# A change to a kernel

A Trainium2 kernel in raw Bass. Each change is traced through the code before it is run; then its result is given, and at the end why.

## The inputs

The reference program's inputs, by name, type and shape:

~~~text
L0_attn_u: float32 [4, 1024, 256]
L0_attn_in_w: float32 [256, 768]
L0_attn_in_b: float32 [768]
L0_attn_short_w: float32 [768, 3]
L0_attn_short_b: float32 [768]
L0_attn_mlp_w1: float32 [3, 64]
L0_attn_mlp_b1: float32 [64]
L0_attn_mlp_w2: float32 [64, 64]
L0_attn_mlp_b2: float32 [64]
L0_attn_mlp_w3: float32 [64, 64]
L0_attn_mlp_b3: float32 [64]
L0_attn_mlp_wo: float32 [64, 256]
L0_attn_freq: float32 [1, 64]
L0_attn_filt_bias: float32 [256]
L0_attn_out_w: float32 [256, 256]
L0_attn_out_b: float32 [256]
L0_ffn_w1: float32 [1024, 256]
L0_ffn_b1: float32 [1024]
L0_ffn_w2: float32 [256, 1024]
L0_ffn_b2: float32 [256]
L0_c: float32 [4, 256]
L0_wmod: float32 [256, 1536]
L1_attn_Wq: float32 [256, 1024]
L1_attn_Wk: float32 [256, 256]
L1_attn_Wv: float32 [256, 256]
L1_attn_Wo: float32 [1024, 256]
L1_ffn_Wr: float32 [256, 8]
L1_ffn_br: float32 [8]
L1_ffn_W1: float32 [8, 256, 256]
L1_ffn_b1: float32 [8, 256]
L1_ffn_W2: float32 [8, 256, 256]
L1_ffn_b2: float32 [8, 256]
L1_c: float32 [4, 256]
L1_wmod: float32 [256, 1536]
~~~

## The kernel

This version passes the check below. Parts that the changes do not touch are left out, as marked.

~~~python
from contextlib import ExitStack
import numpy as np
import concourse.bass as bass
from concourse import mybir
F32 = mybir.dt.float32
F32R = mybir.dt.float32r
U32 = mybir.dt.uint32
ALU = mybir.AluOpType
ACT = mybir.ActivationFunctionType
AX = mybir.AxisListType.X
P = 128
B, L, D = 4, 1024, 256
NT = L // P
ND = D // P
HALF = 512
NHALF = L // HALF
EPS = 1e-5
S = 256
# ... lines 19 to 28 left out
HEADS, KV, HD = 16, 4, 64
GQ = HEADS // KV
QCOL, KCOL, VCOL = 0, HEADS * HD, (HEADS + KV) * HD
QKV = (HEADS + 2 * KV) * HD
TURNS = 4 + 2 * (KV - 1)
SCALE = HD ** -0.5
MASKED = -1e30
QRING = 3
PRING = 5
FRING = 3
BLOCKS = tuple((0, j) for j in range(4)) + tuple((1, j) for j in range(8))
NBLK = len(BLOCKS)
LAG = 4
AHEAD = 4
TURN_AT = 6
DVE_LOW = BLOCKS[4:9]
POOL_LOW = tuple(b for b in BLOCKS if b not in DVE_LOW)
PROJECT_AT = {(3, 4): 6, (4, 4): 7, (7, 4): 8, (8, 4): 9}
HIGH_AT = {(0, 4): 4, (1, 2): 5, (3, 9): 6, (4, 9): 7, (7, 9): 8, (8, 9): 9}
LOW_AT = {(0, 6): 4, (1, 5): 5, (3, 11): 6, (4, 11): 7, (7, 11): 8, (8, 11): 9}
STORE_LATE = {0: 4, 1: 5}
COL_BANK = (2, 3, 2, 3, 2, 3, 4, 2, 3, 4, 2, 3)
TURN_BANK = 5
STORE_FIRST = {4: 6, 5: 7, 8: 8, 9: 9}
def row_bank(u, i):
    if i >= 4:
        return 4 + 2 * (i % 2)
    return ((4, 6, 5, 7) if u == 1 else (6, 7, 5, 6))[i]
def rows_at(u, n):
    if u == 0 and n < 4:
        rows = [(1, 2 * n), (1, 2 * n + 1)]
    elif n < 4:
        rows = [(u + 1, AHEAD + n)]
    else:
        rows = [(u + 2, n - 8)] if n >= 8 else []
    return [(w, i) for w, i in rows if w < HEADS]
EXPERTS, TOPK = 8, 2
E_ORDER = (4, 2, 5, 3, 0, 1)
VBANK = (0, 3, 0, 3)
LN_FFN, LN_ATT, LN_MOE, LN_NEXT = range(4)
SCALED_BY_ACT = ((LN_FFN, 0), (LN_ATT, 0), (LN_ATT, 1))
NLOADED = 10
EACH = {"re_done": 4, "pv_done": 192, "tap_done": 12, "vrow_done": 4, "re_copied": 4, "hT_done": 16,
        "gelu_done": 16, "rope_hi": 10, "v_copied": 4, "rest_stored0": 32, "next_loaded": 48, "rest_stored1": 32,
        "q_loaded1": 160, "q2_loaded1": 128, "nmr_done": 16, "exp_done": 192, "o_done": 32, "egelu_done": 8,
        "mod_picked": 2, "conv_done": 6, "vx_done": 2, "y_dve": 7, "prod_done": 3, "re_read": 2, "yv_done": 4,
# ... lines 75 to 81 stand in the diff
        "k_loaded0": 48, "w1_loaded0": 16, "w1_loaded1": 16, "expert_loaded0": 48, "expert_loaded1": 48,
        "x_next_loaded": 16, "l0_loaded": 112}
SETUP = -1
MADE = {"mod_picked": 1, "var_done": 2, "rstd_done": 2, "hrow_done": 8, "hT_done": 4, "h_lo_done": 4}
PI_DOWN = 3.1415925
TWO_PI_HI = 6.28125
TWO_PI_LO = float(2 * np.pi - 6.28125)
ROUND = float(1.5 * 2 ** 23)
def shape_constants():
    n = np.arange(2 * S)[:, None]
    f = np.arange(S)[None, :] + 0.5
    ang = np.pi * ((n * (2 * f)) % (4 * S)) / (2 * S) * 1.0
    fwd = np.concatenate([np.cos(ang), np.sin(ang)], axis=1)
    fwd = fwd.reshape(2, ST, P, 2 * S).transpose(2, 0, 1, 3)
    inv = np.concatenate([np.sin(ang[S:]), -np.cos(ang[S:]), np.cos(ang[S:]) + np.sin(ang[S:])], axis=1).T / S
    inv = inv.reshape(3 * ST, P, S).transpose(1, 0, 2)
    t = np.linspace(0.0, 1.0, L, dtype=np.float32)[:, None]
    tr = np.linspace(0.0, L - 1.0, L, dtype=np.float32)[:, None]
    w = (2.0 * np.pi * tr / L).astype(np.float32)
    fr = np.float32(0.0001)
    z = np.concatenate([t, np.cos(fr * w), -np.sin(fr * w)], axis=-1)
    deltas = np.linspace(np.log(0.01) / 1.5, np.log(0.01) / 0.3, D, dtype=np.float32)[None, :]
    decay = np.exp(-t * np.abs(deltas)).reshape(NT, P, D).transpose(1, 0, 2)
    inv_freq = np.float32(1.0) / np.float32(10000.0) ** (np.arange(0, HD, 2, dtype=np.float32) / np.float32(HD))
    freqs = np.arange(L, dtype=np.float32)[:, None] * inv_freq[None, :]
    emb = np.concatenate([freqs, freqs], axis=-1)
    cos, sin = np.cos(emb)[:, 0::2], np.sin(emb)[:, 0::2]
    rope = np.tile(np.stack([cos.T, sin.T], axis=1), (P // (HD // 2), 1, 1))
    c = lambda a: np.ascontiguousarray(a, dtype=np.float32)
    return {"fwd": c(fwd), "inv": c(inv), "zT": c(z.T), "decay": c(decay), "rope": c(rope)}
def adaln_hyena_binffn_gqa_moe(nc, d, out, gate_scratch, kf_scratch, q_scratch, k_scratch, inverse_scratch, scratch):
    es = ExitStack()
    with es:
        def sb(name, shape, dt=F32, stack=es):
            return stack.enter_context(nc.sbuf_tensor(name, shape, dt))
        def sem(name):
            return es.enter_context(nc.semaphore(name))
        x = sb("x", [P, NT, D])
        identr = sb("identr", [P, P], F32R)
        ident = identr[:, :].bitcast(F32)
        wqkv = sb("wqkv", [P, 2, ND, QKV], F32R)
        wo = sb("wo", [P, HEADS * HD // P, D])
        rope = sb("rope", [P, 2, L])
        mrow = sb("mrow", [P, L])
        wr = sb("wr", [P, 2, ND, EXPERTS], F32R)
# ... lines 127 to 204 left out
        with ExitStack() as a:
            with ExitStack() as a3:
# ... lines 207 to 210 left out
                k2 = sb("k2", [HD + 1, 2, L], F32R, a3)
# ... lines 212 to 236 left out
            n = k if k < 4 else 1 if k == 4 else 2 + k % 2
            return oT[:, 2 * n:2 * n + 2, :].rearrange("p a n -> p (a n)").rearrange("p (k n) -> p k n", n=HALF)
        def split_of(k):
            if k < 2:
                return psplit[:, 2 * k:2 * k + 2, :, :]
            elif k != 3:
                whole = hrow[:, :, :].rearrange("p t n -> p (t n)").rearrange("p (x n) -> p x n", x=4)
            else:
                whole = work[:, :, :]
            return whole.bitcast(F32R).rearrange("p (a e) n -> p a e n", a=2)
        def flat_split(k):
            return split_of(k).rearrange("p a e n -> p (a e) n").bitcast(F32)
        osum = work[0:HD + 1, :, :].rearrange("p (u c) n -> p u (c n)", u=2)
        def full(n):
            r = n % FRING
            return pT[:, r, :] if r < FRING - 1 else mix[:, 4:6, :].rearrange("p k n -> p (k n)")
        def vfull(t):
            return pT[:, t // 2, :] if t < 4 else oT[:, 0, (t - 4) * D:(t - 2) * D]
        def stored_at(k):
            if k in (0, 2):
                return k_scratch[:, :, k // 2 * HALF:(k // 2 + 1) * HALF]
            h, g = (k // 2, 0) if k < 4 else (k % 2, k // 2 - 1)
            return q_scratch[g % 2, :, :, h * HALF:(h + 1) * HALF]
        def store_rest(dma, eng, k):
            eng.wait_ge(*at("rope_lo", k + 1))
            r = 32 if k % 2 == 0 else HD
            dma(stored_at(k)[r:P], flat_split(k)[r:P]).then_inc(s[f"rest_stored{k // 2}"], 16)
        def load_next(dma, h):
            cols = slice(h * HALF, (h + 1) * HALF)
            one = flat_split(2 * h + 1)[32:HD]
            for half in (0, HD):
                dma(qhh[half:half + HD, 1, cols].bitcast(F32), one[:, 0:2])\
                    .then_inc(q_loaded(1)[0] if h else s["next_loaded"], 16)
            dma(q2[0:HD, 1, cols].bitcast(F32), one[:, 2:4])\
                .then_inc(q2_loaded(1)[0] if h else s["next_loaded"], 16)
        ps = es.enter_context(nc.psum_tensor("ps", [P, 8, HALF], F32))
        weights_stored = sem("weights_stored")
        stored = sem("stored")
        names = ["loaded", "loaded_filter", "loaded_first", "loaded_layers", "loaded_c", "loaded_windows", "loaded_mod0", "loaded_mod1", "loaded_in", "loaded_qkv", "loaded_w1", "loaded_w2", "loaded_rows", "const_made", "filter_angle",
                 "filter_sine", "kern_done", "kf_copied", "kf_mixed", "re_done", "re_copied", "re_read", "abs_done", "silu_done", "gate_rows", "gate_stored",
                 "mod_picked", "x_loaded", "x_next_loaded", "gates_loaded", "gates_mixed", "var_moe", "rstd_moe", "first_hi", "first_lo", "var_next", "rstd_next", "var_done",
                 "rstd_done", "hrow_done", "hT_done", "bias_added", "out_scaled", "tap_made", "tap_done", "edge_done", "conv_done", "vx_done",
                 "vrow_done", "prod_done", "y_dve", "y_pool", "yv_done", "gelu_done", "g_lo_done", "h_lo_done",
                 "w1_split", "sgn_done", "raw_used", "qkv_split", "loaded_late", "l0_loaded", "rope_a", "rope_done", "rope_done_dve", "rope_hi",
                 "rope_lo", "rest_stored0", "rest_stored1", "rope_stored0", "rope_stored1", "first_rows0", "first_rows1", "first_cols", "next_loaded",
# ... lines 282 to 288 stand in the diff
        for n in names:
            s[n] = sem(n)
        ready = [sem(f"ready{i}") for i in range(8)]
        freed = [sem(f"freed{i}") for i in range(8)]
        now = {"batch": SETUP}
        def at(name, n):
            if now["batch"] == SETUP:
                return s[name], n
            return s[name], n + MADE.get(name, 0) + now["batch"] * EACH.get(name, 0)
        def m_loaded(u):
            return at(f"m_loaded{u % 2}", 16 * (u // 2 + 1))
        def q_loaded(u):
            return at(f"q_loaded{u % QRING}", 32 * (u // QRING + (u % QRING > 0)))
        def q2_loaded(u):
            return at(f"q2_loaded{u % 2}", 16 * (u // 2 + u % 2))
        def k_loaded(g):
            return at(f"k_loaded{g % 2}", 48 * (g // 2 + g % 2))
        def low_made(n):
            u, (c, j) = n // NBLK, BLOCKS[n % NBLK]
            if (c, j) in POOL_LOW:
                return at("low_pool", len(POOL_LOW) * u + POOL_LOW.index((c, j)) + 1)
            return at("low_dve", len(DVE_LOW) * u + DVE_LOW.index((c, j)) + 1)
        def spectrum_read(j):
            if j == 1:
                return at("prod_done", NB - 1)
            if j == 2:
                return at("re_read", 2)
            return at("y_dve", NB + 1 if j == 0 else NB + 3)
        def copy_read(j):
            if j == 0:
                return at("y_dve", 1)
            if j == 1:
                return at("prod_done", 1)
            return at("re_read", 1)
        def rope_stored(k):
            return at(f"rope_stored{k % 2}", 16 * (k // 2 - 1))
        def rope_sum(k):
            return at("rope_done_dve", 1) if k == 3 else at("rope_done", k + 1 if k < 3 else k)
        class Banks:
            def __init__(self):
                self.reset()
            def reset(self):
                self.low, self.batch = 0, 0
                self.at, self.uses, self.frees, self.owner, self.chunk = 0, [0] * 8, [0] * 8, [None] * 8, {}
            def take(self, pe, key, n=1, until=None, at=None, counted=True):
                if at is None:
                    while self.at % n:
                        self.at += 1
                    b = self.low + self.at % (8 - self.low)
# ... lines 338 to 367 left out
        def _(pe):
# ... lines 369 to 461 left out
            for h in range(NHALF):
                normed(0, h)
            for m in range(1, NB):
                kernel_spectrum(m)
            def h_ready(k, h):
                pe.wait_ge(*at("h_lo_done", (k * NHALF + h + 1) * ND))
            def project(k, col, banks=(None, None)):
                for e in range(2):
                    b = bk.take(pe, ("rope", k, e), until=at("rope_a", 2 * k + e + 1),
                                at=banks[e])
                    h, c = k % 2 if k >= 4 else k // 2, col + e * P
                    split_mm(ps[:, b, :], lambda a, q: wqkv[:, a, q, c:c + P],
                             lambda a, q: hT[:, a, q, h * HALF:(h + 1) * HALF], ND).then_inc(ready[b], 1)
            def project_values(h):
                for t in range(4 * h, 4 * h + 4, 2):
                    b = bk.take(pe, ("v", t), until=at("v_copied", t // 2 + 1))
                    for u in range(2):
                        i = split_mm(ps[:, b, u * KV * HD:(u + 1) * KV * HD],
                                     lambda a, q: hT[:, a, q, (t + u) * P:(t + u + 1) * P],
                                     lambda a, q: wqkv[:, a, q, VCOL:QKV], ND)
                    i.then_inc(ready[b], 1)
            def score_rows(u, i):
                g, r, n = u // GQ, u % QRING, (i + 1) * P
                b = bk.take(pe, ("rows", u, i), 1 if n <= HALF else 2, at=row_bank(u, i) if u else None)
                if u == 0 and i % 4 == 0:
                    pe.wait_ge(*at(f"first_rows{i // 4}", 16 * 4))
                elif u and i == 0:
                    if u == 1:
                        pe.wait_ge(*at("next_loaded", 16 * 3))
                    pe.wait_ge(*q_loaded(u))
                    if u % GQ == 0:
                        pe.wait_ge(*k_loaded(g))
                for c in range(0, n, HALF):
                    e = min(n, c + HALF)
                    q = mm(ps[:, b + c // HALF, 0:e - c], qhh[:, r, i * P:(i + 1) * P], khl[:, g % 2, c:e],
                           start=True, stop=True)
                q.then_inc(ready[b], 1)
            def turn_maxima(u):
                b = bk.take(pe, ("nm", u), until=at("nmr_done", u + 1), at=TURN_BANK if u else None)
                pe.wait_ge(*at("nm_done", u + 1))
                tr(ps[0:NT, b, 0:P], nm[:, u % 2, :], ident[:, :]).then_inc(ready[b], 1)
            def columns(u, c, j):
                lo, hi = max(c * HALF, j * P), (c + 1) * HALF
                b = bk.take(pe, ("cols", u, c, j), until=at("exp_done", NBLK * u + 4 * c + j + 1),
# ... lines 506 to 511 stand in the diff
                    pe.wait_ge(*m_loaded(u))
                return b, lo, hi
            def score_high(u, c, j, b, lo, hi):
                g, r = u // GQ, u % QRING
                mm(ps[:, b, 0:hi - lo], khl[:, g % 2, j * P:(j + 1) * P], qhh[:, r, lo:hi], start=True, stop=False)
            def score_low(u, c, j, b, lo, hi):
                g, diagonal = u // GQ, j * P >= c * HALF
                i = mm(ps[:, b, 0:hi - lo], k2[:, g % 2, j * P:(j + 1) * P], q2[:, u % 2, lo:hi], start=False,
                       stop=not diagonal)
                if not diagonal:
                    i.then_inc(ready[b], 1)
            def score_mask(u, c, j, b, lo, hi):
                if j * P >= c * HALF:
                    if u == c == j == 0:
                        pe.wait_ge(*at("causal_made", 1))
                    mm(ps[:, b, 0:P], identr[:, :], causal[:, :], start=False, stop=True).then_inc(ready[b], 1)
            def value(u, c, j, part):
                g, n = u // GQ, NBLK * u + 4 * c + j
                lo, hi = max(c * HALF, j * P), (c + 1) * HALF
                if part == 0:
                    if j == 0:
                        bk.take(pe, ("pv", u, c), until=at("o_done", NHALF * u + c + 1), at=c, counted=False)
                        if u == c == 0:
                            pe.wait_ge(*at("v_done", NT // 2))
                    pe.wait_ge(*at("exp_done", n + 1))
                o = ps[0:HD + 1, c, lo - c * HALF:HALF]
                high, low = psplit[:, n % PRING, 0, 0:hi - lo], psplit[:, n % PRING, 1, 0:hi - lo]
                if part == 0:
                    mm(o, vhi[:, g, j, :], high, start=j == 0, stop=False)
                elif part == 1:
                    mm(o, vlo[:, g, j, :], high, start=False, stop=False)
                else:
                    pe.wait_ge(*low_made(n))
                    mm(o, vhi[:, g, j, :], low, start=False, stop=j == 4 * c + 3).then_inc(s["pv_done"], 1)
            def values(u, c, j):
                for part in range(3):
                    value(u, c, j, part)
            def slot(u, n):
                cols = BLOCKS[n] + columns(u, *BLOCKS[n])
                late = NBLK * u + n >= LAG
                old = (u if n >= LAG else u - 1,) + BLOCKS[n - LAG]
                narrow = late and cols[4] - cols[3] == P
                def rows():
                    for w, i in rows_at(u, n):
                        score_rows(w, i)
# ... lines 557 to 650 left out
            for bi in range(B):
                begin(bi)
                pe.wait_ge(*at("h_lo_done", 0))
# ... lines 654 to 680 left out
                for t in range(0, NT, 2):
                    b = bk.take(pe, ("ffn2", t))
                    for u in range(2):
                        if u == 0 and t % 4 == 0:
                            pe.wait_ge(*at("g_lo_done", NH1 * (t // 4 + 1)))
                        if (t, u) == (NT - 2, 1):
                            normed(LN_ATT, 0)
# ... lines 688 to 691 left out
                h_ready(LN_ATT, 0)
                project(0, KCOL)
                project(1, QCOL)
                normed(LN_ATT, 1)
                project_values(0)
                h_ready(LN_ATT, 1)
# ... lines 698 to 701 left out
                bk.low = 2
# ... lines 703 to 731 left out
                bk.low = 0
# ... lines 733 to 757 left out
        def _(act):
# ... lines 759 to 788 left out
            def normed(k, h, mod):
                for dt in range(ND):
                    n = (k * NHALF + h) * ND + dt
                    b = bk.wait(act, ("ln", k, h, dt))
                    if n >= 2:
                        act.wait_ge(*at("h_lo_done", n - 1))
# ... lines 795 to 809 left out
            def high(k):
                act.wait_ge(*rope_sum(k))
                if k == 4:
                    act.wait_ge(*at("rest_stored1", 16 * 2))
                    act.wait_ge(*at("first_rows1", 16 * 4))
                    act.wait_ge(*at("first_cols", 16 * 4))
                    act.wait_ge(*q_loaded(1))
                    act.wait_ge(*q2_loaded(1))
                if k >= 5:
                    act.wait_ge(*rope_stored(k - 1))
                A(split_of(k)[:, 0], turned(k)[:, 0:2, :], ACT.Copy).then_inc(s["rope_hi"], 1)
# ... lines 821 to 825 left out
            def exps(u, c, j):
# ... lines 827 to 832 left out
                if n < 2:
                    act.wait_ge(*at("v_done", n + 1))
                if n >= PRING:
                    act.wait_ge(*at("pv_done", n - PRING + 1))
# ... lines 837 to 839 left out
                A(psplit[:, n % PRING, 0, 0:hi - lo], ps[:, b, 0:hi - lo], ACT.Exp, scale=SCALE)\
                    .then_inc(s["exp_done"], 1)
            def summed(u, c):
                act.wait_ge(*at("pv_done", NBLK * u + 8 * c + 4))
                if c == 0 and u >= 2:
                    act.wait_ge(*at("oT_done", u - 1))
                A(osum[:, u % 2, c * HALF:(c + 1) * HALF], ps[0:HD + 1, c, :], ACT.Copy).then_inc(s["o_done"], 1)
            def value_rows(h):
                for t in range(4 * h, 4 * h + 4, 2):
                    b = bk.wait(act, ("v", t))
                    A(vhi[:, :, t:t + 2, 0:HD].rearrange("p g t n -> p t g n"),
                      ps[:, b, :].rearrange("p (t g n) -> p t g n", t=2, g=KV), ACT.Copy)
                    A(vfull(t), ps[:, b, :], ACT.Copy).then_inc(s["v_copied"], 1)
            def gated_rows(dt):
                for h in range(NHALF):
                    b = bk.wait(act, ("vrow", dt, h))
                    A(vrow[:, 4 * h:4 * h + 4, dt * P:(dt + 1) * P],
                      ps[:, b, :].rearrange("p (t n) -> p t n", t=4), ACT.Copy).then_inc(s["vrow_done"], 1)
            for bi in range(B):
                begin(bi)
                act.wait_ge(*at("tap_made", 1))
                for n, e in enumerate(E_ORDER):
                    if n == 5:
                        gated_rows(0)
                    dst = tapped(e)
                    for h in range(NHALF):
                        b = bk.wait(act, ("up", n, h))
                        A(dst[:, h * HALF:(h + 1) * HALF], ps[:, b, :], ACT.Identity, scale=short_w[:, e, 2:3],
                          bias=tap_b[:, e:e + 1]).then_inc(s["tap_done"], 1)
                gated_rows(1)
                for j in range(NB):
                    act.wait_ge(*at("re_done", j + 1))
                    if j:
                        act.wait_ge(*copy_read(j - 1))
                    A(work[:, 3, :], ps[:, VBANK[j], :], ACT.Copy).then_inc(s["re_copied"], 1)
                act.wait_ge(*at("mod_picked", 1))
                act.wait_ge(weights_stored, 16 * 4)
                normalise(LN_FFN, 0)
                normed(LN_FFN, 0, modb[:, 0, 2:4])
                for h in range(NHALF):
                    for n in range(NH1):
                        if (h, n) == (0, FFN_TURN):
                            normed(LN_FFN, 1, modb[:, 0, 2:4])
                        b = bk.wait(act, ("ffn1", h, n))
                        m = h * NH1 + n
                        if m >= 4:
                            act.wait_ge(*at("g_lo_done", m - 3))
                        args = {"scale": alpha1[:, n:n + 1], "bias": ffn_b1[:, n:n + 1]}
                        if m < ACT_HIGH:
                            A(gT[:, 0, n, 0:HALF], ps[:, b, :], ACT.Gelu, **args)
                        A(gfull[:, m % 4, :], ps[:, b, :], ACT.Gelu, **args).then_inc(s["gelu_done"], 1)
                normalise(LN_ATT, 0)
# ... lines 892 to 900 stand in the diff
                act.wait_ge(*at("first_rows1", 16 * 4))
                store_rest(nc.scalar.dma_start, act, 0)
                store_rest(nc.scalar.dma_start, act, 1)
                load_next(nc.scalar.dma_start, 1)
                turn_maxima(0)
                A(rden[:, 0, 0:1], neghalf[:, 0:1], ACT.Exp)
                for u in range(HEADS):
                    for n, (c, j) in enumerate(BLOCKS):
                        exps(u, c, j)
                        if n == LAG and u:
                            summed(u - 1, 1)
                        if n == TURN_AT and u + 1 < HEADS:
                            turn_maxima(u + 1)
                        if n == 8:
                            summed(u, 0)
                        if (u, n) in HIGH_AT:
                            high(HIGH_AT[u, n])
                summed(HEADS - 1, 1)
                b = bk.wait(act, ("first",))
                for dt in range(ND):
                    args = {"bias": modb[:, 1, 2, dt:dt + 1], "scale": modb[:, 1, 3, dt:dt + 1]}
                    A(first_full[:, dt:dt + 1], ps[:, b, dt * P:dt * P + 1], ACT.Identity, **args)
                    q = A(first[:, 0, dt:dt + 1], ps[:, b, dt * P:dt * P + 1], ACT.Identity, **args)
                q.then_inc(s["first_hi"], 1)
                for h in range(NHALF):
                    normed(LN_MOE, h, modb[:, 1, 2:4])
                    for k in range(TOPK):
                        if h == 0:
                            act.wait_ge(*at(f"expert_loaded{k}", 16 * 3))
                        for n in range(ND):
                            b = bk.wait(act, ("moe1", k, h, n))
                            A(geT[:, k * ND + n, h * HALF:(h + 1) * HALF], ps[:, b, :], ACT.Gelu,
                              bias=b1e[:, k, n:n + 1]).then_inc(s["egelu_done"], 1)
                if bi + 1 < B:
                    for h in range(NHALF):
                        normed(LN_NEXT, h, modn)
        @block.vector
        def _(dve):
            begin(SETUP)
            V = nc.vector
            def modulation(layer):
                b = bk.wait(dve, ("modT", layer))
                V.tensor_copy(modT[:, layer, :, :, :].rearrange("p k t b -> p (k t b)"), ps[:, b, 0:4 * ND * B])\
                    .then_inc(freed[b], 1)
                dve.drain()
# ... lines 946 to 999 left out
            for t in range(0, NT, 2):
# ... lines 1001 to 1006 left out
                if t == 0:
                    dve.wait_ge(*at("x_loaded", 16))
# ... lines 1009 to 1028 left out
            def h_low(k, h):
                for dt in range(ND):
# ... lines 1031 to 1033 left out
                    V.tensor_tensor(hT[:, 1, dt, cols], hfull[:, n % 2, :], hT[:, 0, dt, cols].bitcast(F32),
                                    ALU.subtract).then_inc(s["h_lo_done"], 1)
# ... lines 1036 to 1094 left out
            def rotate(k):
                cols = slice(0, HALF) if (k % 2 if k >= 4 else k // 2) == 0 else slice(HALF, L)
                for e in range(2):
                    b = bk.wait(dve, ("rope", k, e))
                    V.tensor_tensor(turned(k)[:, 2 * e:2 * e + 2, :], ps[:, b, :].unsqueeze(1).broadcast_to([P, 2, HALF]),
                                    rope[:, :, cols], ALU.mult).then_inc(s["rope_a"], 1)
# ... lines 1101 to 1106 left out
            def low(k):
                dve.wait_ge(*at("rope_hi", k + 1))
                V.tensor_tensor(split_of(k)[:, 1], turned(k)[:, 0:2, :], split_of(k)[:, 0].bitcast(F32), ALU.subtract)\
                    .then_inc(s["rope_lo"], 1)
# ... lines 1111 to 1119 left out
            def score_low(u, c, j):
                dve.wait_ge(*at("exp_done", NBLK * u + 4 * c + j + 1))
                n, m = NBLK * u + 4 * c + j, HALF - max(0, j * P - c * HALF)
                V.tensor_tensor(psplit[:, n % PRING, 1, 0:m], full(n)[:, 0:m], psplit[:, n % PRING, 0, 0:m].bitcast(F32), ALU.subtract)\
                    .then_inc(s["low_dve"], 1)
            def invert(u):
                dve.wait_ge(*at("sum_loaded", 16 * (u + 1)))
                if u >= 2:
                    dve.wait_ge(*at("inverse_stored", 16 * (u - 1)))
                V.reciprocal(rden[:, u % 2, :], den[:, u % 2, :]).then_inc(s["inverse_done"], 1)
# ... lines 1130 to 1171 left out
            for bi in range(B):
# ... lines 1173 to 1187 left out
                dve.wait_ge(*at("gate_stored", 16))
                multiply(0, 0, Yf[0]).then_inc(s["y_dve"], 1)
                multiply(0, 1, Yf[1]).then_inc(s["y_dve"], 1)
                multiply(1, 1, made[1, 1]).then_inc(s["prod_done"], 1)
                dve.drain()
                V.tensor_tensor(Yf[1], Yf[1], made[1, 1], ALU.add).then_inc(s["y_dve"], 1)
                for i in (2, 3):
                    multiply(0, i, Yf[i]).then_inc(s["y_dve"], 1)
                for i in (2, 3):
                    multiply(1, i, made[1, i]).then_inc(s["prod_done"], 1)
                gate_rows(0)
                multiply(2, 2, made[2, 2]).then_inc(s["re_read"], 1)
                dve.wait_ge(*at("y_pool", 1))
                multiply(2, 3, made[2, 3]).then_inc(s["re_read"], 1)
                dve.drain()
                V.tensor_tensor(Yf[2], Yf[2], made[2, 2], ALU.add).then_inc(s["y_dve"], 1)
                multiply(3, 3, spectrum(3))
                dve.wait_ge(*at("y_pool", 2))
                V.tensor_tensor(Yf[3], Yf[3], made[2, 3], ALU.add)
                dve.drain()
                V.tensor_tensor(Yf[3], Yf[3], spectrum(3), ALU.add).then_inc(s["y_dve"], 1)
                dve.wait_ge(*at("gates_mixed", 1))
                add_to_x("out0", 0, None, bias=1)
                normed(LN_FFN, 0, x)
                gate_rows(1)
                h_low(LN_FFN, 0)
                add_to_x("out0", 1, None, bias=1)
                normed(LN_FFN, 1, x)
                for h in range(NHALF):
                    for n in range(NH1):
                        if (h, n) == (0, FFN_LOW):
                            h_low(LN_FFN, 1)
                        m = h * NH1 + n
                        cols = slice(h * HALF, (h + 1) * HALF)
                        dve.wait_ge(*at("gelu_done", m + 1))
                        if m >= ACT_HIGH:
                            V.tensor_copy(gT[:, 0, n, cols], gfull[:, m % 4, :])
                            dve.drain()
                        V.tensor_tensor(gT[:, 1, n, cols], gfull[:, m % 4, :], gT[:, 0, n, cols].bitcast(F32),
                                        ALU.subtract).then_inc(s["g_lo_done"], 1)
                add_to_x("ffn2", 0, escale[:, 0, :], bias=2)
                normed(LN_ATT, 0, x)
                add_to_x("ffn2", 1, escale[:, 0, :], bias=2, tiles=(4,))
                h_low(LN_ATT, 0)
                add_to_x("ffn2", 1, escale[:, 0, :], bias=2, tiles=(6,))
# ... lines 1233 to 1245 stand in the diff
                rotate(4)
                rotate(5)
                for u in range(HEADS):
                    for n, blk in enumerate(BLOCKS):
                        for w, i in rows_at(u, n):
                            row_maxima(w, i)
                        if n == 4 and u + 1 < HEADS:
                            if u >= 1:
                                dve.wait_ge(*at("nmr_done", u))
                            negate(u + 1)
                        if (u, n) in PROJECT_AT:
                            rotate(PROJECT_AT[u, n])
                        if blk in DVE_LOW:
                            score_low(u, *blk)
                        if n == 5 and u >= 2:
                            scale(u - 2)
                        if n == 9 and u:
                            invert(u - 1)
                        if (u, n) in LOW_AT:
                            low(LOW_AT[u, n])
                scale(HEADS - 2)
                invert(HEADS - 1)
                scale(HEADS - 1)
                add_to_x("out1", 0, gates[:, 2, :], tiles=(0,))
                measure(0)
                add_to_x("out1", 0, gates[:, 2, :], tiles=(2,))
                normalise(0)
                measure(1)
                normalise(1)
                dve.wait_ge(*at("first_hi", 1))
                V.tensor_tensor(first[:, 1, :], first_full[:, :], first[:, 0, :].bitcast(F32), ALU.subtract)\
                    .then_inc(s["first_lo"], 1)
                b = bk.wait(dve, ("router",))
                V.tensor_tensor(score[:, :], ps[0:1, b, 0:EXPERTS], br[:, :], ALU.add).then_inc(freed[b], 1)
                dve.drain()
                V.max(top[:, :], score[:, :])
                dve.drain()
                V.max_index(topi[:, :], top[:, :], score[:, :]).then_inc(s["top_done"], 1)
                add_to_x("out1", 1, gates[:, 2, :], tiles=(4,))
                measure(2)
                h_low(LN_MOE, 0)
                normalise(2)
                split_expert(0)
                split_expert(1)
# ... lines 1290 to 1311 left out
        def _(pool):
            begin(SETUP)
            G = nc.gpsimd
            G.memset(ones[:, :], 1.0)
            G.memset(ident[:, :], 0.0)
            G.memset(mrow[:, :], 0.0)
            G.memset(neghalf[:, :], -0.5)
            pool.drain()
            G.affine_select(out=identr[:, :], in_=ident[:, :], compare_op=ALU.not_equal, fill=1.0, base=0,
                            pattern=[[-1, P]], channel_multiplier=1)
            G.affine_select(out=mrow[:, L - P:L], in_=mrow[:, L - P:L], compare_op=ALU.is_ge, fill=MASKED, base=0,
                            pattern=[[-1, P]], channel_multiplier=1)
            pool.drain().then_inc(s["const_made"], 1)
            def normed(k, h):
                four = slice(4 * h, 4 * h + 4)
                pool.wait_ge(*at("var_done", k * NHALF + h + 1))
                i = G.tensor_tensor(rstd[:, four], var[:, four], neghalf[:, four], ALU.pow)
                if now["batch"] != SETUP and (k, h) in SCALED_BY_ACT:
                    pool.drain()
                    i = G.tensor_tensor(shift[:, four], shift[:, four], rstd[:, four], ALU.mult)
                i.then_inc(s["rstd_done"], 1)
            pool.wait_ge(*at("loaded", 16 * NLOADED))
            G.tensor_tensor(edge[:, :, 1], in_b[:, :], short_w[:, :, 0], ALU.mult)
            G.tensor_tensor(edge[:, :, 0], in_b[:, :], short_w[:, :, 1], ALU.mult)
            G.tensor_tensor(tap_b[:, :], in_b[:, :], short_w[:, :, 2], ALU.mult)
            pool.drain()
            G.tensor_tensor(edge[:, :, 0], edge[:, :, 0], edge[:, :, 1], ALU.add)
            G.tensor_tensor(tap_b[:, :], tap_b[:, :], short_b[:, :], ALU.add)
            pool.drain()
            G.tensor_tensor(tap_b[:, :], tap_b[:, :], edge[:, :, 0], ALU.add)
            pool.drain()
            G.tensor_scalar(edge[:, :, :], edge[:, :, :], -1.0, 0.0, ALU.mult, ALU.add)
# ... lines 1344 to 1346 left out
            def add_bias(h, n):
                for t in range(4 * h, 4 * h + 4, 2):
                    q = G.tensor_tensor(x[:, t:t + 2, :], x[:, t:t + 2, :],
# ... lines 1350 to 1357 left out
            def score_low(u, c, j):
                n, m = NBLK * u + 4 * c + j, HALF - max(0, j * P - c * HALF)
                pool.wait_ge(*at("exp_done", n + 1))
                G.tensor_tensor(psplit[:, n % PRING, 1, 0:m], full(n)[:, 0:m], psplit[:, n % PRING, 0, 0:m].bitcast(F32), ALU.subtract)\
                    .then_inc(s["low_pool"], 1)
            def rotate(k):
                pool.wait_ge(*at("rope_a", 2 * k + 2))
                r = turned(k)
                G.tensor_tensor(r[:, 0, :], r[:, 0, :], r[:, 3, :], ALU.subtract)
                G.tensor_tensor(r[:, 1, :], r[:, 1, :], r[:, 2, :], ALU.add).then_inc(s["rope_done"], 1)
            def value_low(h):
                for t in range(4 * h, 4 * h + 4, 2):
                    pool.wait_ge(*at("v_copied", t // 2 + 1))
                    G.tensor_tensor(vlo[:, :, t:t + 2, 0:HD].rearrange("p g t n -> p t g n"),
                                    vfull(t).rearrange("p (t g n) -> p t g n", t=2, g=KV),
                                    vhi[:, :, t:t + 2, 0:HD].rearrange("p g t n -> p t g n").bitcast(F32),
                                    ALU.subtract).then_inc(s["v_done"], 1)
            for bi in range(B):
                begin(bi)
                pool.drain().then_inc(s["tap_made"], 1)
                for n, e in enumerate(E_ORDER):
                    pool.wait_ge(*at("tap_done", NHALF * n + 1))
                    v = tapped(e)[:, 0:2]
                    G.tensor_tensor(v, v, edge[:, e, :], ALU.add).then_inc(s["edge_done"], 1)
                    if n in (2, 4):
                        pool.wait_ge(*at("conv_done", n))
                        dt = n // 4
                        G.tensor_tensor(vx[:, dt, :], vx[:, dt, :], tapped(ND + dt), ALU.mult).then_inc(s["vx_done"], 1)
                pool.wait_ge(*at("gates_loaded", 16))
                G.tensor_tensor(terms[:, 0, :], rows[:, 0, :], gates[:, 0, :], ALU.mult)
                G.tensor_tensor(terms[:, 1, :], rows[:, 1, :], gates[:, 1, :], ALU.mult)
                G.tensor_tensor(escale[:, 0, :], alpha2[:, :], gates[:, 1, :], ALU.mult)
                G.tensor_scalar(escale[:, 1, :], gates[:, 3, :], 1.0 / TOPK, 0.0, ALU.mult, ALU.add)
                if bi:
                    pool.wait_ge(*at("l0_loaded", 0))
                G.tensor_tensor(out_w[:, :, :], out_w[:, :, :], gates[:, 0, :].unsqueeze(1).broadcast_to([P, ND, D]),
                                ALU.mult).then_inc(s["out_scaled"], 1)
                pool.drain().then_inc(s["gates_mixed"], 1)
                pool.wait_ge(*at("x_loaded", 16))
                for h in range(NHALF):
                    add_bias(h, 0)
                for i in range(2, NB):
                    pool.wait_ge(*at("prod_done", i))
                    pool.wait_ge(*at("y_dve", i + 2))
                    G.tensor_tensor(Yf[i], Yf[i], made[1, i], ALU.add).then_inc(s["y_pool"], 1)
                for h in range(NHALF):
                    normed_then_bias(LN_FFN, h, 1)
                for h in range(NHALF):
                    normed(LN_ATT, h)
                G.memset(causal[:, :].bitcast(F32), 0.0)
                pool.drain()
                G.affine_select(out=causal[:, :], in_=causal[:, :].bitcast(F32), compare_op=ALU.is_ge, fill=MASKED, base=0,
                                pattern=[[1, P]], channel_multiplier=-1).then_inc(s["causal_made"], 1)
# ... lines 1411 to 1424 stand in the diff
                    for n, (c, j) in enumerate(BLOCKS):
                        if (c, j) in POOL_LOW:
                            score_low(u, c, j)
                        if (u, n) in PROJECT_AT:
                            rotate(PROJECT_AT[u, n])
                for c in range(NT // 2):
                    two = slice(2 * c, 2 * c + 2)
                    pool.wait_ge(*at("var_moe", c + 1))
                    G.tensor_tensor(rstd[:, two], var[:, two], neghalf[:, two], ALU.pow).then_inc(s["rstd_moe"], 1)
                if bi + 1 < B:
                    pool.wait_ge(*at("var_next", 1))
                    for h in range(NHALF):
                        four = slice(4 * h, 4 * h + 4)
                        G.tensor_tensor(rstd[:, four], var[:, four], neghalf[:, four], ALU.pow)\
                            .then_inc(s["rstd_next"], 1)
                for k in range(TOPK):
                    pool.wait_ge(*at(f"expert_loaded{k}", 16 * 3))
                G.tensor_tensor(b2e[:, 0, :], b2e[:, 0, :], b2e[:, 1, :], ALU.add)
                pool.drain()
                G.tensor_tensor(terms[:, 2, :], b2e[:, 0, :], escale[:, 1, :], ALU.mult)
                pool.drain()
                pool.wait_ge(*at("hrow_done", (LN_MOE + 1 + (bi + 1 < B)) * NT))
                for h in range(NHALF):
                    add_bias(h, 2)
        @block.sync
        def _(sp):
            begin(SETUP)
            dma = nc.sync.dma_start
            for dst, src in ((zT, d["zT"]), (fb[:, 0:1], d["L0_attn_mlp_b1"])):
                dma(dst, src, allow_slow_non_contiguous=True).then_inc(s["loaded_filter"], 16)
            for dst, src in ((fw23[:, 0, :], d["L0_attn_mlp_w2"]), (fb[:, 1:2], d["L0_attn_mlp_b2"]),
                             (fw23[:, 1, :], d["L0_attn_mlp_w3"]), (fb[:, 2:3], d["L0_attn_mlp_b3"]),
                             (fwo[:, :], d["L0_attn_mlp_wo"])):
                dma(dst, src, allow_slow_non_contiguous=True).then_inc(s["loaded_layers"], 16)
            w1T = x[:, :, :].rearrange("p t n -> p (t n)")
            dma(w1T, d["w1T"].rearrange("p q n -> p (q n)")).then_inc(s["loaded_w1"], 16)
            for dst, src in ((filt_row[:, :], d["filt_b"]), (decay[:, :, :], d["decay"]), (fwd[:, :, :], d["fwd"][:, 0]),
                             (fwd_old[:, :, :], d["fwd"][:, 1])):
                dma(dst, src).then_inc(s["loaded_windows"], 16)
            dma(w1rows[:, :, :], d["L0_ffn_w1"]).then_inc(s["loaded_rows"], 16)
            loads = [(wr_raw[:, :, :], d["wr"]),
                     (inv[:, :, :], d["inv"]), (out_w[:, :, :], d["out_w"]),
                     (br[:, :], d["L1_ffn_br"]), (in_b[:, :], d["in_b"]),
                     (short_w[:, :, :], d["short_w"]), (short_b[:, :], d["short_b"]),
                     (ffn_b1[:, :], d["ffn_b1"]), (rows[:, 0, :], d["L0_attn_out_b"].partition_broadcast(P)),
# ... lines 1470 to 1474 left out
            dma(x[:, :, :], d["x"][0].rearrange("(t p) n -> p t n", p=P)).then_inc(s["x_loaded"], 16)
# ... lines 1476 to 1491 left out
            for bi in range(B):
                begin(bi)
                if bi:
                    sp.wait_ge(stored, 16 * bi)
                    dma(x[:, :, :], d["x"][bi:bi + 1, :, :].rearrange("a (t p) n -> p (a t) n", p=P))\
                        .then_inc(s["x_loaded"], 16)
# ... lines 1498 to 1502 left out
                def load_key(g, cols, done):
# ... lines 1504 to 1506 left out
                    dma(k2[0:HD, g % 2, cols].bitcast(F32), one[:, 0:2]).then_inc(done, 16)
# ... lines 1508 to 1519 left out
                def load_sums(u):
                    sp.wait_ge(*at("o_done", NHALF * (u + 1)))
                    dma(den[:, u % 2, :], osum[HD:HD + 1, u % 2, :]).then_inc(s["sum_loaded"], 16)
                def spread_inverse(u):
                    r = u % 2
                    sp.wait_ge(*at("inverse_done", u + 1))
# ... lines 1526 to 1542 left out
                for h, cols in enumerate(half_of):
                    dma(k2[0:HD, 0, cols].bitcast(F32), key[h][:, 0:2]).then_inc(s["first_cols"], 16)
# ... lines 1545 to 1551 left out
                for u in range(HEADS):
                    g = u // GQ
                    if u:
                        sp.wait_ge(*at("exp_done", NBLK * u))
# ... lines 1556 to 1658 left out
~~~

## The check

Each version is built for the chip and then run in the instruction-level simulator with its race detector on. The run must end, and the outputs must be finite and agree with the reference within bounds. A version can fail by a data race, a semaphore race, a deadlock, NaN or inf, wrong values, a read of memory that it has not written, or a refusal by the build. The simulator fills memory that was never written with NaN and refuses most reads of bytes that still belong to an earlier tile. The race detector takes semaphore waits and drains, with what follows from them, as order. Queue order serves between TensorE's matmuls and transposes, except in the row-tile case below; on another engine it does not order a compute instruction's write after an earlier compute instruction's read, whatever the distance. It also counts as data races, when nothing orders them, two engines on one PSUM bank and 32-partition quadrant, reads included; two matmuls from different row tiles of one tiling mode into one bank and quadrant; and two Pool instructions in which different Q7 cores both read or both write the same 16 partitions, the cores being counted from each operand's start partition. A wait on an engine's compute instruction covers its earlier compute instructions. Most reads of SBUF or PSUM bytes last written under another tensor's name are refused, padding included.

## Change 1, to the kernel above

~~~diff
--- before.py
+++ after.py
@@ -75,7 +75,7 @@
         "var_done": 4, "rstd_done": 4, "var_moe": 4, "rstd_moe": 4, "first_hi": 1, "first_lo": 1, "var_next": 1, "rstd_next": 2, "hrow_done": 32, "h_lo_done": 16, "g_lo_done": 16, "rope_a": 20, "rope_done_dve": 1,
         "rope_lo": 10, "nm_done": 16, "low_dve": 80, "inverse_done": 16, "oT_done": 16, "top_done": 1,
         "w1_split": 2, "x_done": 1, "tap_made": 1, "edge_done": 6, "gates_mixed": 1, "out_scaled": 1, "bias_added": 6, "y_pool": 2,
-        "causal_made": 1, "rope_done": 9, "v_done": 4, "low_pool": 112, "x_loaded": 16,
+        "causal_made": 1, "ones_made": 1, "rope_done": 9, "v_done": 4, "low_pool": 112, "x_loaded": 16,
         "gates_loaded": 16, "first_rows0": 64, "first_cols": 64, "first_rows1": 64, "m_loaded0": 128,
         "q_loaded2": 160, "k_loaded1": 96, "m_loaded1": 128, "rope_stored0": 48, "q2_loaded0": 112,
         "q_loaded0": 160, "sum_loaded": 256, "inverse_stored": 256, "inverse_loaded": 256, "rope_stored1": 48,
@@ -282,7 +282,7 @@
                  "q_loaded0",
                  "q_loaded1", "q_loaded2", "q2_loaded0", "q2_loaded1", "k_loaded0", "k_loaded1", "v_done", "nm_done", "nmr_done", "m_loaded0",
                  "m_loaded1", "v_copied",
-                 "exp_done", "causal_made", "low_pool", "low_dve", "pv_done", "o_done", "sum_loaded", "inverse_done",
+                 "exp_done", "causal_made", "ones_made", "low_pool", "low_dve", "pv_done", "o_done", "sum_loaded", "inverse_done",
                  "inverse_stored", "inverse_loaded", "oT_done", "top_done", "w1_loaded0", "w1_loaded1",
                  "expert_loaded0", "expert_loaded1", "egelu_done", "x_done"]
         s = {}
@@ -506,6 +506,7 @@
                             at=COL_BANK[4 * c + j])
                 if c == 0 and j == 0:
                     if u == 0:
+                        pe.wait_ge(*at("ones_made", 1))
                         pe.wait_ge(*at("first_cols", 16 * 4))
                     else:
                         pe.wait_ge(*q2_loaded(u))
@@ -892,9 +893,11 @@
                 normed(LN_ATT, 0, modb[:, 1, 0:2])
                 normalise(LN_ATT, 1)
                 normed(LN_ATT, 1, modb[:, 1, 0:2])
+                high(0)
+                high(1)
                 value_rows(0)
-                for k in range(4):
-                    high(k)
+                high(2)
+                high(3)
                 act.wait_ge(*at("rope_lo", 1))
                 value_rows(1)
                 act.wait_ge(*at("first_rows0", 16 * 4))
@@ -1233,13 +1236,15 @@
                 normed(LN_ATT, 1, x)
                 dve.wait_ge(*at("loaded_late", 16 * 2))
                 rotate(0)
+                rotate(1)
                 h_low(LN_ATT, 1)
-                rotate(1)
+                low(0)
                 rotate(2)
+                low(1)
                 rotate(3)
                 turn_and_add(3)
-                for k in range(4):
-                    low(k)
+                low(2)
+                low(3)
                 for i in range(NT):
                     row_maxima(0, i)
                 negate(0)
@@ -1411,14 +1416,14 @@
                 G.memset(vhi[:, :, :, HD:HD + 1].bitcast(F32), 1.0)
                 G.memset(vlo[:, :, :, HD:HD + 1].bitcast(F32), 0.0)
                 pool.drain()
-                G.memset(k2[HD:HD + 1, :, :].bitcast(F32), 1.0)
-                pool.drain()
-                pool.wait_ge(*at("h_lo_done", (LN_ATT + 1) * NHALF * ND))
                 for k in range(3):
                     rotate(k)
                 pool.wait_ge(*at("rope_lo", 4))
                 value_low(0)
                 value_low(1)
+                pool.drain()
+                G.memset(k2[HD:HD + 1, :, :].bitcast(F32), 1.0).then_inc(s["ones_made"], 1)
+                pool.drain()
                 rotate(4)
                 rotate(5)
                 for u in range(HEADS):
~~~

### Trace

1. Hunks in order.
 - `EACH` and the name list gain `ones_made`, 1 per batch.
 - PE `columns(0,0,0)` gains a wait on `ones_made`.
 - ACT issues `high(0)`, `high(1)` before `value_rows(0)`, then `high(2)`, `high(3)`. This touches psplit, hrow, work, pT, vhi and vfull.
 - DVE order becomes `rotate(0) rotate(1) h_low(LN_ATT,1) low(0) rotate(2) low(1) rotate(3) turn_and_add(3) low(2) low(3)`. This touches oT, psplit, hT and rope_a/rope_lo.
 - Pool loses the `h_lo_done` wait before `rotate(0..2)`. The memset of k2 row HD moves after `value_low(1)`, between two drains, and increments `ones_made`.

2. Counting of `ones_made`. `at` gives `n + MADE.get(name,0) + batch*EACH`; MADE has no entry. Batch 0 waits for 1, batch 1 for 2, batch 3 for 4. Pool increments once per batch, since the memset stands outside the `u` loop. One incrementer and one waiter, always rising: no semaphore race in it. The name is in the list that builds `s`, so it exists. One more semaphore raises no visible trouble.

3. Does PE read row 64 of k2 before it is written? The only printed reader is `score_low`, `k2[:, g % 2, j*P:(j+1)*P]`, 65 partitions. Its first trip, u=0 c=0 j=0, is preceded in `slot` by `columns(0,0,0)`, which waits on `ones_made`, then on `first_cols` for rows 0 to 63. The memset covers `k2[HD:HD+1, :, :]`, both parities, so g=1 (u=4) is covered by the same wait on the same queue. A middle trip, batch 2, waits for 3, which needs that batch's memset. Closed by `pe.wait_ge(*at("ones_made", 1))`.

4. Can the moved memset race with PE's reads in the previous batch? Pool's `score_low` for its late blocks waits on `exp_done` of u=15, whose ACT exp waited on PE's finished block. The next batch's Pool work follows those waits. The last block, (1,7), is index 11 and not in `DVE_LOW`, so Pool itself waits for it. DMA writes to k2 cover partitions 0 to 63, not 64. No overlap.

5. Pool core rule. The memset starts at partition 64, so counted from its start it is core 0 touching partitions 64 to 79, while `value_low` and `rotate(4)` use another core there. The Trainium skill's GPSIMD page says that consecutive Pool instructions are no barrier between Q7 cores. `pool.drain()` stands before and after the memset, which orders both neighbours. The neighbours `value_low(1)` and `rotate(4)` touch other buffers besides. With the old drain gone, `rotate(0)` follows the drain after the vhi/vlo memsets.

6. Does the DVE order deadlock? DVE `rotate(1)` needs PE `project(1, QCOL)`. PE issues `project(0)`, `project(1)` before `normed(LN_ATT, 1)`, needing only `h_ready(LN_ATT,0)`, i.e. `h_lo_done` 6, made by `h_low(LN_ATT,0)` earlier on DVE. So `rotate(0)` and `rotate(1)` complete. `h_low(LN_ATT,1)` needs ACT `normed(LN_ATT,1)`, issued before `high(0)`; its `h_lo_done` waits are 5 and 6. Done.
 `low(0)` waits `rope_hi` 1. ACT `high(0)` waits `rope_done` 1, Pool `rotate(0)` waits `rope_a` 2, already made. `rotate(2)` needs PE's third projection, after `h_ready(LN_ATT,1)` (8), made. `low(1)` needs `high(1)`, which needs `rope_done` 2, `rope_a` 4, made before. No cycle.

7. Does ACT's new order hold banks that PE needs? `project_values(0)` keeps two banks until `v_copied` 1 and 2. ACT now copies them after `high(1)`, which needs only work from projections 0 and 1. PE cannot be blocked by those banks before giving ACT its inputs, as both projections precede `project_values(0)`. `high(2)` then follows `value_rows(0)`, and `value_rows(1)` still follows `high(3)`, as before. Lines 698 to 701 are left out, but whichever order they use, `value_rows(1)` had the same predecessors `high(0..3)` earlier.

8. Pool: `rope_lo` 4 needs `low(3)`, needing `high(3)`, needing `rope_done_dve` from `turn_and_add(3)`, which precedes `low(2)` on DVE. `value_low(1)` needs `v_copied` 4, from ACT after `high(3)` and `rope_lo` 1. Then `ones_made`. PE reaches `columns(0,0,0)` only after the projections and values of this chain, so the new wait closes no loop on the printed lines.

9. Overwrite of turned(0). `vfull(4)` and `vfull(6)` are `oT[:, 0, 0:512]` and `[512:1024]`. They lie on `turned(0)[:, 0:2]`. Readers are Pool `rotate(0)`, which `high(0)` waits for, `high(0)` on ACT and `low(0)` on DVE. `act.wait_ge(*at("rope_lo", 1))` stays before `value_rows(1)`, and `low(0)` is still the first rope_lo, having waited on `high(0)`. `value_rows(0)` writes pT and vhi, not oT. Ordered.

10. Overwrite of hrow and work. `split_of(2)` is hrow, read by PE's transposes for LN_ATT half 1. `high(2)` waits `rope_done` 3, which follows DVE `rotate(2)`, which follows PE's third projection, which follows the transposes. `split_of(3)` is work; `high(3)` follows DVE `turn_and_add(3)`. Both still come after `h_low(LN_ATT,1)`, so losing Pool's wait changes nothing for them.

11. What did the removed wait carry? It made `rope_done` 1 and 2, hence `high(0)` and `high(1)`, follow `h_low(LN_ATT,1)`. Now ACT may write `psplit[:,0]` and `psplit[:,2]` while `h_low` reads hfull and hT; DVE `rotate(1)` also writes `oT[:,2:4]` before it. Would those bytes overlap hfull? Its declaration is left out. `h_low` uses hfull in every layernorm. The old code already wrote `oT[:,0:2]` by `rotate(0)` and pT by `value_rows(0)` without that order. psplit itself cannot be settled from printed lines; nothing printed makes it an alias of hfull. Other earlier users, gT and FFN weights, are closed by PE: projection 0 follows all ffn2 matmuls, and `high(0)` follows projection 0 through `rope_a`.

12. Counts under the new order: rope_a increments run k=0,1,2,3 with two each; rope_hi and rope_lo run 0,1,2,3; h_lo_done keeps its sequence. So `low(1)`'s wait for 2, `store_rest(0)`'s for 1 and Pool's for 4 keep their meaning. `rotate(4)` on DVE rewrites `oT[:,2:4]`, turned(1): its readers are Pool `rotate(1)`, `high(1)` (both covered by low(1)'s wait) and `low(1)` itself, followed by row maxima that wait on PE, which follows `first_rows`, DMAs that carry finished split halves.

13. Forecast. No fault is met on the printed lines. The riskiest new access is PE's read of k2 row 64, closed by the `ones_made` wait; second is the earlier `high(0)` write into psplit, resting on an unseen layout of hfull. A pass is expected, and a data race is the next likeliest result.

Verdict before the run: it passes the check (chance of passing: 77 in 100).

### Result

The version passed the check. It also gave the right result on a Trainium2 chip.

## Why change 1 passed

A near version failed with a data race:

~~~text
RaceCondition: Serialization hazard (Pool instruction with Q7 core 4 writing SBUF partitions 64-79 then Pool instruction with Q7 core 0 writing SBUF partitions 64-79): the earlier instruction is Pool instruction #64 and engine Pool is only synchronized with Pool instructions through #60 when the current instruction issues; two Q7 cores both reading, or both writing, the same 16 SBUF partitions at the same time can corrupt data and hang the Pool engine (seen on trn2 hardware). Make the Pool engine wait for the earlier instruction's completion before it issues the current one.
Earlier instruction:
[cut]
~~~

From that version to this one:

~~~diff
--- before.py
+++ after.py
@@ -1422,5 +1422,7 @@
                 value_low(0)
                 value_low(1)
+                pool.drain()
                 G.memset(k2[HD:HD + 1, :, :].bitcast(F32), 1.0).then_inc(s["ones_made"], 1)
+                pool.drain()
                 rotate(4)
                 rotate(5)
~~~

The moved line is `G.memset(k2[HD:HD + 1, :, :].bitcast(F32), 1.0)`, and its start partition is HD = 64. By the settled rule, Q7 cores are counted from an operand's start partition, so core 0 writes partitions 64-79 there. `value_low` writes `vlo[:, ...]` from partition 0, so core 4 writes those same partitions. The check counts two such Pool instructions as a race when nothing orders them, even though the buffers differ. The Trainium skill's GPSIMD page likewise says consecutive Pool instructions are no barrier between cores.

The near version lacked both drains around the memset. Its message names core 4 in Pool instruction #64, then core 0, on partitions 64-79, with Pool synchronized only through #60. The pair is likely the last `value_low(1)` subtraction and the memset. The `pool.drain()` before the memset removes that hazard.

The `pool.drain()` after it orders the memset before `rotate(4)`, which is the mirrored case. A version lacking only that drain was not run.

For the data, PE first reads row 64 of `k2` after `pe.wait_ge(*at("ones_made", 1))`. Pool reaches 1, 2, 3, 4 over the four batches, matching the wait. This version also gave the right result on a Trainium2 chip.

The trace in hindsight. The forecast was right. Step 5 decided it: core 0 at partition 64 against another core, closed by the two drains, which is the hazard that the near version's message shows. Step 3 closed the read of row 64 through `ones_made`.

The recounted values agree: `h_lo_done` 5 and 6 for the normed waits, 6 and 8 for `h_ready`, `rope_a` 2 and 4, and `v_copied` 1 and 2.

Step 11 left open where psplit and hfull lie; the pass settles that the check found no race there, not the layout. Steps 4, 7, 8, 10, 11 and 12 rested partly on left-out lines, such as PE's order around the projections and the first-row DMAs.

To carry over. When a Pool instruction whose operand starts at a partition other than 0 is moved, count Q7 cores from each operand's start and check that a drain or wait separates it from both new Pool neighbours, even where the buffers differ.
